# Moving the rotary-embedding add of the attention phase from the Vector engine to the GpSimd queue

A Trainium2 kernel in raw Bass, reviewed for correctness before it was run.

## The reference

~~~python
import numpy as np
import jax
import jax.numpy as jnp
def _softmax(x, axis=-1):
    return jax.nn.softmax(x, axis=axis)
def _gelu(x):
    return jax.nn.gelu(x, approximate=True)
def _silu(x):
    return jax.nn.silu(x)
def _sigmoid(x):
    return jax.nn.sigmoid(x)
def _layernorm(x, axis=-1, eps=1e-05):
    m = jnp.mean(x, axis=axis, keepdims=True)
    v = jnp.var(x, axis=axis, keepdims=True)
    return (x - m) / jnp.sqrt(v + eps)
def _scatter_add(tgt, idx, src, axis=0):
    return tgt.at[idx].add(src)
def _segment_sum(src, seg, n):
    return jax.ops.segment_sum(src, seg, n)
kernel_name = 'mk_adaln_attn_ffn_d1_seqx_r4_f1e08c'
def setup_inputs(seed: int=0):
    np.random.seed(seed)
    _w = jnp.asarray
    def _rec_inputs():
        import jax
        import jax.numpy as jnp
        _rk = jax.random.key(seed)
        x = -7.109e-05 + 0.9999 * jax.random.normal(jax.random.fold_in(_rk, 1), (32, 64, 1024), jnp.float32)
        _lenS = 64 - jax.random.randint(jax.random.fold_in(_rk, 7), (32,), 0, max(1, 64 // 4) + 1, jnp.int32)
        _lenS2 = 64 - jax.random.randint(jax.random.fold_in(_rk, 8), (32,), 0, max(1, 64 // 4) + 1, jnp.int32)
        itok_B_0_15 = jax.random.randint(jax.random.fold_in(_rk, 11), (32,), 0, 16, jnp.int32)
        itok_B_0_7 = jax.random.randint(jax.random.fold_in(_rk, 12), (32,), 0, 8, jnp.int32)
        itok_B_2182_4065 = jax.random.randint(jax.random.fold_in(_rk, 14), (32,), 2182, 4066, jnp.int32)
        return (x, itok_B_0_15, itok_B_0_7, itok_B_2182_4065, _lenS)
    x, itok_B_0_15, itok_B_0_7, itok_B_2182_4065, _lenS = _rec_inputs()
    def _L0_cond_setup():
        import jax, jax.numpy as jnp
        import numpy as np
        B, C, T = (64, 64, 1024)
        S, D = (16, 64)
        key = jax.random.key(seed)
        k1, k2, k3 = jax.random.split(key, 3)
        x = jax.random.normal(k1, (B, C, T), dtype=jnp.float32)
        condition = jax.random.randint(k2, (B,), 0, S, dtype=jnp.int64)
        bound = float(np.sqrt(6.0 / C))
        weights = jax.random.uniform(k3, (S, C, D), dtype=jnp.float32, minval=-bound, maxval=bound)
        return {'x': x, 'condition': condition, 'weights': weights}
    _L0_cond_all = _L0_cond_setup()
    _L0_cond_in = {k: v for k, v in _L0_cond_all.items() if k in ('weights',)}
    del _L0_cond_all
    def _L0_attn_setup():
        import jax, jax.numpy as jnp
        import numpy as np
        import math
        B, S, H = (1, 512, 1024)
        NH, NKV, HD = (32, 8, 128)
        GS = 128
        WBITS = 4
        ZERO = float(2 ** (WBITS - 1))
        THETA = 10000.0
        def _dequant_matmul(x, qw, scales):
            w = (qw.astype(jnp.float32) - ZERO) * jnp.repeat(scales, GS, axis=0)
            return x @ w
        def _rope_tables(seq_len, dtype):
            inv_freq = 1.0 / THETA ** (jnp.arange(0, HD, 2, dtype=jnp.float32) / HD)
            freqs = jnp.arange(seq_len, dtype=jnp.float32)[:, None] * inv_freq
            emb = jnp.concatenate([freqs, freqs], axis=-1)
            return (jnp.cos(emb).astype(dtype), jnp.sin(emb).astype(dtype))
        def _rotate_half(x):
            x1, x2 = jnp.split(x, 2, axis=-1)
            return jnp.concatenate([-x2, x1], axis=-1)
        def _apply_rope(x, cos, sin):
            return x * cos[None, None] + _rotate_half(x) * sin[None, None]
        key = jax.random.key(seed)
        ks = jax.random.split(key, 9)
        small = lambda k, shp: jax.random.uniform(k, shp, jnp.float32) * 0.01 + 0.001
        return {'hidden_states': jax.random.normal(ks[0], (B, S, H), jnp.float32), 'scales_q': small(ks[1], (H // GS, NH * HD)), 'scales_k': small(ks[2], (H // GS, NKV * HD)), 'scales_v': small(ks[3], (H // GS, NKV * HD)), 'scales_o': small(ks[4], (NH * HD // GS, H)), 'qw_q': jax.random.randint(ks[5], (H, NH * HD), 0, 2 ** WBITS, jnp.int32), 'qw_k': jax.random.randint(ks[6], (H, NKV * HD), 0, 2 ** WBITS, jnp.int32), 'qw_v': jax.random.randint(ks[7], (H, NKV * HD), 0, 2 ** WBITS, jnp.int32), 'qw_o': jax.random.randint(ks[8], (NH * HD, H), 0, 2 ** WBITS, jnp.int32)}
    _L0_attn_all = _L0_attn_setup()
    _L0_attn_in = {k: v for k, v in _L0_attn_all.items() if k in ('scales_q', 'scales_k', 'scales_v', 'scales_o', 'qw_q', 'qw_k', 'qw_v', 'qw_o')}
    del _L0_attn_all
    def _L0_cond2_setup():
        import jax, jax.numpy as jnp
        import numpy as np
        SESSION_CHANNELS = [128, 160, 192, 224, 240, 248, 252, 64]
        N_SESS = len(SESSION_CHANNELS)
        B, MAX_C, MAX_T = (16, 64, 1024)
        HID, N_SRC = (128, 64)
        key = jax.random.key(seed)
        ks = jax.random.split(key, 7)
        session_ids = jax.random.randint(ks[0], (B,), 0, N_SESS)
        chan_table = jnp.asarray(SESSION_CHANNELS)
        channel_counts = chan_table[session_ids]
        seq_lens = jax.random.randint(ks[1], (B,), MAX_T // 2, MAX_T + 1)
        x = jax.random.normal(ks[2], (B, MAX_C, MAX_T), jnp.float32)
        cmask = (jnp.arange(MAX_C)[None, :] < channel_counts[:, None]).astype(x.dtype)
        tmask = (jnp.arange(MAX_T)[None, :] < seq_lens[:, None]).astype(x.dtype)
        x = x * cmask[:, :, None] * tmask[:, None, :]
        lim1 = 1.0 / np.sqrt(MAX_C)
        W_sess = jax.random.uniform(ks[3], (N_SESS, MAX_C, HID), jnp.float32, -lim1, lim1)
        b_sess = jax.random.uniform(ks[4], (N_SESS, HID), jnp.float32, -lim1, lim1)
        lim2 = 1.0 / np.sqrt(HID)
        W2 = jax.random.uniform(ks[5], (HID, N_SRC), jnp.float32, -lim2, lim2)
        b2 = jax.random.uniform(ks[6], (N_SRC,), jnp.float32, -lim2, lim2)
        return dict(x=x, session_ids=session_ids, channel_counts=channel_counts, seq_lens=seq_lens, W_sess=W_sess, b_sess=b_sess, W2=W2, b2=b2)
    _L0_cond2_all = _L0_cond2_setup()
    _L0_cond2_in = {k: v for k, v in _L0_cond2_all.items() if k in ('W_sess', 'b_sess', 'W2', 'b2')}
    del _L0_cond2_all
    def _L0_ffn_setup():
        import jax, jax.numpy as jnp
        import numpy as np
        NUM_EXPERTS = 8
        TOP_K = 2
        RANK = 16
        LORA_ALPHA = 32
        SCALING = LORA_ALPHA / RANK
        key = jax.random.key(seed)
        ks = jax.random.split(key, 6)
        B, S, D_IN, D_OUT = (4, 512, 1024, 1024)
        x = jax.random.normal(ks[0], (B, S, D_IN), dtype=jnp.float32)
        W_base = jax.random.normal(ks[1], (D_OUT, D_IN), dtype=jnp.float32) * 0.02
        b_base = jax.random.normal(ks[2], (D_OUT,), dtype=jnp.float32) * 0.02
        W_router = jax.random.normal(ks[3], (NUM_EXPERTS, D_IN), dtype=jnp.float32) * 0.02
        A = jax.random.normal(ks[4], (NUM_EXPERTS, RANK, D_IN), dtype=jnp.float32) * 0.02
        Bm = jax.random.normal(ks[5], (D_OUT, RANK), dtype=jnp.float32) * 0.02
        Bm = jnp.broadcast_to(Bm, (NUM_EXPERTS, D_OUT, RANK)) * jnp.arange(1, NUM_EXPERTS + 1, dtype=jnp.float32)[:, None, None] * 0.2
        return {'x': x, 'W_base': W_base, 'b_base': b_base, 'W_router': W_router, 'A': A, 'B': Bm}
    _L0_ffn_all = _L0_ffn_setup()
    _L0_ffn_in = {k: v for k, v in _L0_ffn_all.items() if k in ('W_base', 'b_base', 'W_router', 'A', 'B')}
    del _L0_ffn_all
    return {'x': x, 'itok_B_0_15': itok_B_0_15, 'itok_B_0_7': itok_B_0_7, 'itok_B_2182_4065': itok_B_2182_4065, '_lenS': _lenS, 'L0_cond_weights': _L0_cond_in['weights'], 'L0_attn_scales_q': _L0_attn_in['scales_q'], 'L0_attn_scales_k': _L0_attn_in['scales_k'], 'L0_attn_scales_v': _L0_attn_in['scales_v'], 'L0_attn_scales_o': _L0_attn_in['scales_o'], 'L0_attn_qw_q': _L0_attn_in['qw_q'], 'L0_attn_qw_k': _L0_attn_in['qw_k'], 'L0_attn_qw_v': _L0_attn_in['qw_v'], 'L0_attn_qw_o': _L0_attn_in['qw_o'], 'L0_cond2_W_sess': _L0_cond2_in['W_sess'], 'L0_cond2_b_sess': _L0_cond2_in['b_sess'], 'L0_cond2_W2': _L0_cond2_in['W2'], 'L0_cond2_b2': _L0_cond2_in['b2'], 'L0_ffn_W_base': _L0_ffn_in['W_base'], 'L0_ffn_b_base': _L0_ffn_in['b_base'], 'L0_ffn_W_router': _L0_ffn_in['W_router'], 'L0_ffn_A': _L0_ffn_in['A'], 'L0_ffn_B': _L0_ffn_in['B']}
def reference(x, itok_B_0_15, itok_B_0_7, itok_B_2182_4065, _lenS, L0_cond_weights, L0_attn_scales_q, L0_attn_scales_k, L0_attn_scales_v, L0_attn_scales_o, L0_attn_qw_q, L0_attn_qw_k, L0_attn_qw_v, L0_attn_qw_o, L0_cond2_W_sess, L0_cond2_b_sess, L0_cond2_W2, L0_cond2_b2, L0_ffn_W_base, L0_ffn_b_base, L0_ffn_W_router, L0_ffn_A, L0_ffn_B):
    import jax
    import jax.numpy as jnp
    def _L0_cond_ref(x, condition, weights):
        import jax, jax.numpy as jnp
        import numpy as np
        B, C, T = (64, 64, 1024)
        S, D = (16, 64)
        W = weights[condition]
        return jnp.einsum('bct,bcd->bdt', x, W)
    def _L0_attn_ref(hidden_states, scales_q, scales_k, scales_v, scales_o, qw_q, qw_k, qw_v, qw_o):
        import jax, jax.numpy as jnp
        import numpy as np
        import math
        B, S, H = (1, 512, 1024)
        NH, NKV, HD = (32, 8, 128)
        GS = 128
        WBITS = 4
        ZERO = float(2 ** (WBITS - 1))
        THETA = 10000.0
        def _dequant_matmul(x, qw, scales):
            w = (qw.astype(jnp.float32) - ZERO) * jnp.repeat(scales, GS, axis=0)
            return x @ w
        def _rope_tables(seq_len, dtype):
            inv_freq = 1.0 / THETA ** (jnp.arange(0, HD, 2, dtype=jnp.float32) / HD)
            freqs = jnp.arange(seq_len, dtype=jnp.float32)[:, None] * inv_freq
            emb = jnp.concatenate([freqs, freqs], axis=-1)
            return (jnp.cos(emb).astype(dtype), jnp.sin(emb).astype(dtype))
        def _rotate_half(x):
            x1, x2 = jnp.split(x, 2, axis=-1)
            return jnp.concatenate([-x2, x1], axis=-1)
        def _apply_rope(x, cos, sin):
            return x * cos[None, None] + _rotate_half(x) * sin[None, None]
        b, s, _ = hidden_states.shape
        q = _dequant_matmul(hidden_states, qw_q, scales_q).reshape(b, s, NH, HD).transpose(0, 2, 1, 3)
        k = _dequant_matmul(hidden_states, qw_k, scales_k).reshape(b, s, NKV, HD).transpose(0, 2, 1, 3)
        v = _dequant_matmul(hidden_states, qw_v, scales_v).reshape(b, s, NKV, HD).transpose(0, 2, 1, 3)
        cos, sin = _rope_tables(s, hidden_states.dtype)
        q = _apply_rope(q, cos, sin)
        k = _apply_rope(k, cos, sin)
        rep = NH // NKV
        k = jnp.repeat(k, rep, axis=1)
        v = jnp.repeat(v, rep, axis=1)
        scores = jnp.einsum('bhqd,bhkd->bhqk', q, k) / math.sqrt(HD)
        causal = jnp.tril(jnp.ones((s, s), dtype=bool))
        scores = jnp.where(causal[None, None], scores, jnp.finfo(scores.dtype).min)
        attn = jax.nn.softmax(scores.astype(jnp.float32), axis=-1).astype(q.dtype)
        ctx = jnp.einsum('bhqk,bhkd->bhqd', attn, v)
        ctx = ctx.transpose(0, 2, 1, 3).reshape(b, s, NH * HD)
        return _dequant_matmul(ctx, qw_o, scales_o)
    def _L0_cond2_ref(x, session_ids, channel_counts, seq_lens, W_sess, b_sess, W2, b2):
        import jax, jax.numpy as jnp
        import numpy as np
        SESSION_CHANNELS = [128, 160, 192, 224, 240, 248, 252, 64]
        N_SESS = len(SESSION_CHANNELS)
        B, MAX_C, MAX_T = (16, 64, 1024)
        HID, N_SRC = (128, 64)
        cmask = (jnp.arange(x.shape[1])[None, :] < channel_counts[:, None]).astype(x.dtype)
        xm = x * cmask[:, :, None]
        W = W_sess[session_ids]
        b = b_sess[session_ids]
        h = jnp.einsum('bct,bch->bht', xm, W) + b[:, :, None]
        h = jax.nn.gelu(h, approximate=False)
        out = jnp.einsum('bht,hs->bst', h, W2) + b2[None, :, None]
        tmask = (jnp.arange(x.shape[2])[None, :] < seq_lens[:, None]).astype(x.dtype)
        return out * tmask[:, None, :]
    def _L0_ffn_ref(x, W_base, b_base, W_router, A, B):
        import jax, jax.numpy as jnp
        import numpy as np
        NUM_EXPERTS = 8
        TOP_K = 2
        RANK = 16
        LORA_ALPHA = 32
        SCALING = LORA_ALPHA / RANK
        bs, seq, d_in = x.shape
        T = bs * seq
        xf = x.reshape(T, d_in)
        base = xf @ W_base.T + b_base
        logits = xf @ W_router.T
        rw, sel = jax.lax.top_k(logits, TOP_K)
        rw = jax.nn.softmax(rw, axis=-1)
        onehot = jax.nn.one_hot(sel, NUM_EXPERTS, dtype=rw.dtype)
        w = jnp.einsum('tk,tke->te', rw, onehot)
        h = jnp.einsum('td,erd->ter', xf, A)
        lora = jnp.einsum('ter,te,eor->to', h, w, B) * SCALING
        return (base + lora).reshape(bs, seq, -1)
    x = x + _L0_attn_ref(_L0_cond_ref(x, itok_B_0_15, L0_cond_weights), L0_attn_scales_q, L0_attn_scales_k, L0_attn_scales_v, L0_attn_scales_o, L0_attn_qw_q, L0_attn_qw_k, L0_attn_qw_v, L0_attn_qw_o)
    x = x + _L0_ffn_ref(_L0_cond2_ref(x, itok_B_0_7, _lenS, itok_B_2182_4065, L0_cond2_W_sess, L0_cond2_b_sess, L0_cond2_W2, L0_cond2_b2), L0_ffn_W_base, L0_ffn_b_base, L0_ffn_W_router, L0_ffn_A, L0_ffn_B)
    return x
_drawn_inputs = setup_inputs
def setup_inputs(seed=0):
    import zlib
    import numpy as np
    out = dict(_drawn_inputs(seed))
    spreads = {}
    factors = {'L0_cond2_b_sess': 5.488,
     'L0_cond2_b2': 2.782,
     'L0_ffn_b_base': 5.362,
     'L0_ffn_W_router': 3.672,
     'L0_ffn_A': 3.523,
     'L0_ffn_B': 3.444}
    for name, (base, spread) in spreads.items():
        noise = np.random.default_rng([zlib.crc32(name.encode()), seed]).standard_normal(out[name].shape)
        drawn = base * np.exp(spread * noise) if base else spread * noise
        out[name] = jnp.asarray(drawn.astype(out[name].dtype))
    for name, factor in factors.items():
        out[name] = (out[name] * factor).astype(out[name].dtype)
    return out
~~~

## The kernel before

This version passed the check below.

Parts that the change does not touch are left out, as marked.

~~~python
import math
from contextlib import ExitStack
import concourse.bass as bass
from concourse import mybir
B, SEQ, H = 32, 64, 1024
TOK = B * SEQ
HD, NH, NKV = 128, 32, 8
REP = NH // NKV
HID, NEXP, RANK = 128, 8, 16
P = 128
KT = H // P
CH = 512
NC = TOK // CH
CB = CH // SEQ
CT = CH // P
NT = TOK // P
UNITS = ("k", 0, 1, 2, 3)
NU = len(UNITS)
LANES = ((0, (0, 2, 4)), (4, (1, 3)))
ROUNDS = 3 * KT
def quanta(r):
    found = []
# ... lines 23 to 27 left out
QUANTA = [q for r in range(ROUNDS) for q in quanta(r)]
NQ = len(QUANTA)
DONE = {q: n + 1 for n, q in enumerate(QUANTA)}
SCALED = {}
# ... lines 32 to 34 left out
NS = len(SCALED)
SLOTS = (3,) * 4 + (2,) * 18 + (0,) * 2
TILE_SLOTS = 6
YT = 2 * CT
ATTEND_AT = (2, 5, 8, 10, 11, 14)
LAST_AT = (0, 3, 9, 12, 15, 20)
VALUES_AT = (18, 20, 22, 23)
V_PIECES, WO_PIECES = 2, 2 * REP
PIECES = V_PIECES + WO_PIECES
INT_PIECES = 2 * NU
INT_BATCHES = ((0, 4), (4, 7), (7, 10))
W_BITS = 11
H_BITS = 14
QKV_DOWN = 2.0 ** -26
P_UP = 2.0 ** 14
TINY = 2.0 ** -100
EXPONENT = 0x7F800000
WB_STATS = 2 * KT
WB_PIECES = 2 * KT
A_PIECES = 2
def build(nc, x, cond_rep, ids_rep, seq_rep, len_rep, cond_w, s_q, s_q_cols, s_k, s_v, s_o, q_q, q_k, q_v, q_o,
# ... lines 56 to 58 left out
    ALU, ACT, X = mybir.AluOpType, mybir.ActivationFunctionType, mybir.AxisListType.X
    MAX = bass.bass_isa.ReduceOp.max
    ds = bass.ds
    ctx = ExitStack()
    with ctx:
        def sb(name, shape, dt):
            return ctx.enter_context(nc.sbuf_tensor(name, shape, dt))
        def pb(name, shape=(P, CH), dt=f32):
            return ctx.enter_context(nc.psum_tensor(name, list(shape), dt))
        def sem(name):
            return ctx.enter_context(nc.semaphore(name))
        y = sb("y", [P, NT, H], f32)
        hid = sb("hid", [P, 2, KT, TOK], f16)
        INT_END = NU * KT * P
        V_END = INT_END + 2 * KT * P
        OUT_END = V_END + 2 * REP * H
        CB_END = OUT_END + 2 * REP * CH
        wts = sb("wts", [P, CB_END + 2 * CH], f16)
        w_int = wts[:, 0:INT_END].rearrange("p (u k n) -> p u k n", u=NU, k=KT)
        w_v = wts[:, INT_END:V_END].rearrange("p (l k n) -> p l k n", l=2, k=KT)
        w_out = wts[:, V_END:OUT_END].rearrange("p (h l n) -> p h l n", h=REP, l=2)
# ... lines 80 to 82 left out
        int_stage = [int_even[:, :], wts[:, CB_END:].bitcast(i32)]
        sc_raw = sb("sc_raw", [P, NU * KT], f32)
        sc_safe = sb("sc_safe", [P, NU * KT], f32)
        sc_inv = sb("sc_inv", [P, NU * KT], f32)
        ratio = sb("ratio", [P, NU * KT], f32)
        work = sb("work", [P, 5632], f32)
        stage = work[:, 0:2048].rearrange("p (s w n) -> p s w n", s=2, w=2)
        w32 = work[:, 2048:3072].rearrange("p (s n) -> p s n", s=2)
        ra = work[:, 3072:4096].rearrange("p (s n) -> p s n", s=2)
        rb = work[:, 4096:4608]
        sm = work[:, 4608:5632].rearrange("p (h b s) -> p h b s", h=2, b=CB)
        qb = sb("qb", [P, 2, 2, CB, 2, SEQ], f16)
        kb = sb("kb", [P, 2, CH], f16)
        vb = sb("vb", [P, 2, CT, HD], f16)
# ... lines 97 to 99 left out
        cbs = [cb, cb_odd]
        rmax = sb("rmax", [P, 2, CB], f32)
        rsum = sb("rsum", [P, 2, CB], f32)
        rinv = sb("rinv", [P, 2, CB], f32)
        cos_t = sb("cos_t", [P, SEQ], f32)
        sin_t = sb("sin_t", [P, SEQ], f32)
# ... lines 106 to 127 left out
        names = """consts_in idx_in stats_in stats2_in wc_zero
# ... lines 129 to 131 left out
                   dq_scaled dq_hi w_ready int_ready sc_raw_in sc_step sc_inv sc_ready
                   u_done u_scaled u_read rope_sum rope_hi qk_ready v_done v_hi v_read
                   scores_done masked rowmaxed shifted exps summed inverted probs probs_hi probs_split
                   tp_done pt_copied pv_done ctx_hi ctx_split o_done y_added wb_read
# ... lines 136 to 140 left out
        S = {n: sem(n) for n in names.split()}
# ... lines 142 to 161 left out
        wstage = sm.rearrange("p h b s -> p h (b s)")
        vm = rb
        lg = vm[:, 0:128].rearrange("p (t e) -> p t e", t=NT)
        le = vm[:, 128:256].rearrange("p (t e) -> p t e", t=NT)
# ... lines 166 to 202 left out
        UNIT_SCALE = {u: col(S4 + {"k": 1, "v": 2}.get(u, 0)) for u in UNITS}
        UNIT_SCALE = [col(S4 + 1)] + [col(S4)] * (NU - 1)
# ... lines 205 to 246 left out
        ACT_CHUNKS = 2
# ... lines 248 to 252 left out
        def _(sp):
# ... lines 254 to 304 left out
            for c in range(NC):
                with sp.Fori(CT * c, CT * (c + 1)) as i:
                    load_cond(sp, i, 0, c)
                    if c >= ACT_CHUNKS:
# ... lines 309 to 319 left out
            for i in range(V_PIECES, PIECES):
                load_piece(0, i)
            with sp.Fori(1, NKV) as g:
                for p in range(INT_PIECES):
                    load_int(g, p)
                    if p == 1:
                        load_scales(g)
                for i in range(PIECES):
                    load_piece(g, i)
            sp.wait_ge(S["w_ready"], PIECES * NKV)
            for k in range(WB_STATS):
                if k >= 2:
                    sp.wait_ge(S["wb_read"], k - 1)
                sp.dma_start(w32[:, k % 2, :], w_base_t[P * (k // 2):P * (k // 2 + 1), CH * (k % 2):CH * (k % 2 + 1)]).then_inc(wb_in[k % 2], 16)
            sp.wait_ge(S["int_ready"], INT_PIECES * NKV)
            sp.dma_start(sidx, ids_rep[0:1, :]).then_inc(S["idx_in"], 16)
            sp.wait_ge(S["idx_in"], 32)
            with sp.Fori(0, NT) as i:
                for odd in range(2):
                    s = sp.value_load(sidx[0:1, ds(i * 2 + odd, 1)], min_val=0, max_val=7)
                    sp.dma_start(ws[SEQ * odd:SEQ * (odd + 1), ds(i, 1), :],
                                 w_sess[ds(s, 1), :, :].rearrange("a c d -> c a d")).then_inc(S["wsess_in"], 16)
            for dst, src in ((b2_t, b2.partition_broadcast(P)), (w2_t, w2), (bs_t, b_sess), (ids_t, ids_rep),
                             (len_t, len_rep), (seq_t, seq_rep), (row_t, row_of), (tt_t, t_of), (tri_t, tri),
                             (id32, ident32), (wr_t, w_router_t.rearrange("(k p) e -> p k e", p=P))):
                sp.dma_start(dst, src).then_inc(S["c2_in"], 16)
            sp.wait_ge(S["qk_ready"], NU * NKV * NC)
            sp.wait_ge(S["wb_read"], WB_STATS)
            at[0] = 2048
            load_stats(a_t.rearrange("(k p) n -> p k n", p=P), 1024, "stats2_in", work)
            load_stats(w_router_t.rearrange("(k p) e -> p k e", p=P), 64, "stats2_in", work)
            load_stats(w2, 64, "stats2_in", work)
            load_stats(w_sess.rearrange("s (q c) d -> (s q) (c d)", q=16), 512, "stats2_in", work)
            load_stats(b_sess.rearrange("s (q d) -> (s q) d", q=16), 8, "stats2_in", work)
            sp.wait_ge(S["probs_split"], 2 * NKV * NC)
            for z in range(WB_PIECES + A_PIECES):
                if z >= 2:
                    sp.wait_ge(S["wf_split"], z - 1)
                dst = wstage[:, z % 2, :]
                if z < A_PIECES:
                    dst = dst.rearrange("p (k n) -> p k n", k=4)
                    src = a_t[CH * z:CH * (z + 1), :].rearrange("(k p) n -> p k n", p=P)
                else:
                    k, n0 = (z - A_PIECES) // 2, 512 * (z % 2)
                    src = w_base_t[P * k:P * (k + 1), n0:n0 + 512]
                sp.dma_start(dst, src).then_inc(wf_in[z % 2], 16)
                if z == 1:
                    sp.wait_ge(S["o_done"], YT * NKV * NC)
                    sp.dma_start(bc_t, b_cat).then_inc(S["bcat_in"], 16)
            sp.wait_ge(S["xf_split"], 2 * NT)
            for n in range(2):
                sp.dma_start(bb[n], b_base[512 * n:512 * (n + 1)].partition_broadcast(P)).then_inc(S["bb_in"], 16)
            for t in range(NT):
                sp.wait_ge(S["result"], 2 * (t + 1))
                sp.dma_start(out[P * t:P * (t + 1), :], y[:, t, :]).then_inc(S["stored"], 16)
            sp.wait_ge(S["stored"], 16 * NT)
        @block.gpsimd
        def _(gp):
            gp.memset(wc, 0.0).then_inc(S["wc_zero"], 1)
            def over_partitions(ready, count, lo, hi, done):
                gp.wait_ge(S[ready], count)
                gp.partition_all_reduce(top[:, lo:hi], stat[:, lo:hi], P, MAX).then_inc(S[done], 1)
            over_partitions("stat_w", 1, T_CW, T_S4 + 4, "top_w")
            for c in range(NC):
                over_partitions("stat_x", c + 1, T_X + c, T_X + c + 1, "top_x")
            over_partitions("stat_wb", 1, T_WB, T_WB + 1, "top_wb")
            over_partitions("stat_c2", 1, T_A, T_W2 + 1, "top_c2")
            over_partitions("stat_c2", 1, T_WS, T_BS + 1, "top_c2")
            over_partitions("stat_x1", 1, T_X1, T_X1 + 1, "top_x1")
            for i in range(NT):
                for kh in range(2):
                    gp.wait_ge(S["src_biased"], 2 * i + kh + 1)
                    tmp = src_tmp[i % 2][kh].rearrange("p (k e s) -> p k e s", e=2, s=SEQ)
                    gp.tensor_tensor(tmp, tmp, tm_t[:, 4 * kh:4 * kh + 4, 2 * i:2 * i + 2].unsqueeze(3).broadcast_to([P, 4, 2, SEQ]),
                                     ALU.mult).then_inc(S["src_ready"], 1)
        @block.vector
        def _(dve):
            chain = [0]
            def link(ins):
                chain[0] += 1
                ins.then_inc(S["scal"], 1)
                dve.wait_ge(S["scal"], chain[0])
            def dequant_scale(g, i):
                slot = i % 2
                dve.wait_ge(staged[slot], 16 * PIECES * g + 32 * (i // 2 + 1))
                need(dve, "w_ready", PIECES * g + (i - 1))
                dve.scalar_tensor_tensor(out=w32[:, slot, :], in0=stage[:, slot, 0, :].bitcast(i32), scalar=-8.0,
                                         in1=stage[:, slot, 1, :], op0=ALU.add, op1=ALU.mult).then_inc(S["dq_scaled"], 1)
            def dequant_split(g, i):
                dve.wait_ge(S["dq_hi"], PIECES * g + (i + 1))
                dve.scalar_tensor_tensor(out=piece_dst(i, 1), in0=w32[:, i % 2, :], scalar=piece_scale(i),
                                         in1=piece_dst(i, 0), op0=ALU.mult, op1=ALU.subtract).then_inc(S["w_ready"], 1)
            def absmax(to, src, axis=X):
                return dve.tensor_reduce(to, src, axis, ALU.max, apply_absolute_value=True)
            def pow2(scale, inverse, of, n, b, bits_up):
                link(dve.tensor_scalar_max(of, of, TINY))
                link(dve.tensor_single_scalar(bits[:, b:b + n], of.bitcast(i32), EXPONENT, ALU.bitwise_and))
                link(dve.tensor_scalar(col(scale, n).bitcast(i32), bits[:, b:b + n], -1.0, float((254 + bits_up) << 23), ALU.mult, ALU.add))
                return dve.tensor_scalar(col(inverse, n), bits[:, b:b + n].bitcast(f32), 2.0 ** -bits_up, None, ALU.mult)
            dve.wait_ge(S["stats_in"], 80)
            at = 0
            for n, size in ((T_CW, 512), (T_S4, 256), (T_S4 + 1, 64), (T_S4 + 2, 64), (T_S4 + 3, 256)):
                last = absmax(stat[:, n:n + 1], raw[:, at:at + size])
                at += size
            last.then_inc(S["stat_w"], 1)
            def scales_inverted(g):
# ... lines 426 to 428 left out
                dve.wait_ge(S["sc_step"], 4 * g + 1)
                for n, lo, hi in ((1, 0, KT), (0, KT, NU * KT)):
                    dve.tensor_scalar(sc_safe[:, lo:hi], sc_inv[:, lo:hi], col(FLOOR + n), col(FLOOR2 + n), ALU.is_lt,
                                      ALU.mult).then_inc(S["sc_step"], 1)
                dve.wait_ge(S["sc_step"], 4 * g + 3)
                dve.tensor_tensor(sc_safe[:, :], sc_safe[:, :], sc_raw[:, :], ALU.add).then_inc(S["sc_step"], 1)
                dve.wait_ge(S["sc_step"], 4 * g + 4)
                dve.reciprocal(sc_inv[:, :], sc_safe[:, :]).then_inc(S["sc_inv"], 1)
            def unit_ratios(g, first, end):
                dve.wait_ge(S["sc_inv"], g + 1)
                to, safe, inv = (t[:, :].rearrange("p (u k) -> p u k", u=NU) for t in (ratio, sc_safe, sc_inv))
                dve.tensor_tensor(to[:, first:end, 0:KT - 1], safe[:, first:end, 0:KT - 1], inv[:, first:end, 1:KT], ALU.mult)
                for u in range(first, end):
# ... lines 442 to 461 left out
            for c in range(NC):
# ... lines 463 to 470 left out
                if c == 0:
                    scales_inverted(0)
                    unit_ratios(0, 0, 3)
                    unit_ratios(0, 3, NU)
                if c + 1 < NC:
                    chunk_scale(c + 1)
# ... lines 477 to 504 left out
                dve.wait_ge(S["scales_ready"], 1)
            def small_operands():
                for n, (dst, src, scale) in enumerate(small_parts()):
                    dve.wait_ge(S["small_hi"], n + 1)
                    dve.scalar_tensor_tensor(out=dst(1), in0=src, scalar=scale, in1=dst(0), op0=ALU.mult,
                                             op1=ALU.subtract).then_inc(S["small_split"], 1)
                dve.tensor_scalar(hot_t, ids_t, row_t[0:NEXP, :], None, ALU.is_equal).then_inc(S["onehot_made"], 1)
                dve.tensor_scalar(cm_t, len_t, row_t, None, ALU.is_gt)
                dve.tensor_tensor(tm_t, seq_t.unsqueeze(1).broadcast_to([P, KT, B]), tt_t.unsqueeze(2).broadcast_to([P, KT, B]),
                                  ALU.is_gt).then_inc(S["masks_made"], 1)
            def mask_sessions():
                dve.wait_ge(S["masks_made"], 1)
                dve.wait_ge(S["wsess_in"], 16 * B)
                dve.tensor_tensor(ws, ws, cm_t.unsqueeze(2).broadcast_to([P, NT, HID]), ALU.mult).then_inc(S["wsess_masked"], 1)
            def tables(t, b):
                return t[:, :].unsqueeze(1).broadcast_to([P, b, SEQ])
            def rope_write(u, part):
                if u == 0:
                    return kb[:, part, :].rearrange("p (b s) -> p b s", b=CB)
                return qb[:, (u - 1) // 2, part, :, (u - 1) % 2, :]
            def rope_sum_of(u):
                return ra[:, u % 2, :].rearrange("p (b s) -> p b s", b=CB)
            def rope_mul(p4, u):
                half = HD // 2
                a, b = rope_sum_of(u), rb[:, :].rearrange("p (b s) -> p b s", b=CB)
                src = unit_bank[u][:, :].rearrange("p (b s) -> p b s", b=CB)
                last = KT * u + KT - 1
                dve.wait_ge(S["u_done"], upto(p4, NQ, DONE[u, KT - 1]))
                need(dve, "qk_ready", upto(p4, NU, max(u - 1, 0)))
                dve.scalar_tensor_tensor(out=a, in0=src, scalar=ratio[:, last:last + 1], in1=tables(cos_t, CB),
                                         op0=ALU.mult, op1=ALU.mult)
                need(dve, "rope_sum", upto(p4, NU, u))
                dve.scalar_tensor_tensor(out=b[0:half], in0=src[half:HD], scalar=ratio[half:HD, last:last + 1],
                                         in1=sin_t[half:HD, :].unsqueeze(1).broadcast_to([half, CB, SEQ]), op0=ALU.mult, op1=ALU.mult)
                dve.scalar_tensor_tensor(out=b[half:HD], in0=src[0:half], scalar=ratio[0:half, last:last + 1],
                                         in1=sin_t[0:half, :].unsqueeze(1).broadcast_to([half, CB, SEQ]), op0=ALU.mult,
                                         op1=ALU.mult).then_inc(S["u_read"], 1)
            def rope_add(p4, u):
                a, b = rope_sum_of(u), rb[:, :].rearrange("p (b s) -> p b s", b=CB)
                dve.wait_ge(S["u_read"], upto(p4, NU, u + 1))
                dve.tensor_tensor(a, a, b, ALU.add).then_inc(S["rope_sum"], 1)
            def rope_split(p4, u):
                dve.wait_ge(S["rope_hi"], upto(p4, NU, u + 1))
                dve.tensor_tensor(rope_write(u, 1), rope_sum_of(u), rope_write(u, 0), ALU.subtract).then_inc(S["qk_ready"], 1)
            def v_split(p4):
                dve.wait_ge(S["v_hi"], upto(p4, 1, 1))
                dve.scalar_tensor_tensor(out=vb[:, 1, :, :].rearrange("p t d -> p (t d)"), in0=shared, scalar=QKV_DOWN,
                                         in1=vb[:, 0, :, :].rearrange("p t d -> p (t d)"), op0=ALU.mult,
                                         op1=ALU.subtract).then_inc(S["v_read"], 1)
            def soft_mask(p4, h):
                dve.wait_ge(S["scores_done"], upto(p4, 2, h + 1))
                need(dve, "probs_split", upto(p4, 2, h - 1))
                dve.scalar_tensor_tensor(out=sm[:, h, :, :], in0=shared.rearrange("p (b s) -> p b s", b=CB),
                                         scalar=col(F_SCORE + p4[1]), in1=tables(mask_t, CB), op0=ALU.mult,
                                         op1=ALU.add).then_inc(S["masked"], 1)
            def soft_max(p4, h):
                dve.wait_ge(S["masked"], upto(p4, 2, h + 1))
                dve.reduce_max(rmax[:, h, :], sm[:, h, :, :], X).then_inc(S["rowmaxed"], 1)
            def soft_shift(p4, h):
                dve.wait_ge(S["rowmaxed"], upto(p4, 2, h + 1))
                dve.tensor_tensor(sm[:, h, :, :], sm[:, h, :, :], rmax[:, h, :].unsqueeze(2).broadcast_to([P, CB, SEQ]),
                                  ALU.subtract).then_inc(S["shifted"], 1)
            def soft_norm(p4, h):
                r = upto(p4, 2, h + 1)
                dve.wait_ge(S["exps"], r)
                dve.reduce_sum(rsum[:, h, :], sm[:, h, :, :], X).then_inc(S["summed"], 1)
                dve.wait_ge(S["summed"], r)
                dve.reciprocal(rinv[:, h, :], rsum[:, h, :]).then_inc(S["inverted"], 1)
                dve.wait_ge(S["inverted"], r)
                dve.scalar_tensor_tensor(out=sm[:, h, :, :], in0=sm[:, h, :, :], scalar=P_UP,
                                         in1=rinv[:, h, :].unsqueeze(2).broadcast_to([P, CB, SEQ]), op0=ALU.mult,
                                         op1=ALU.mult).then_inc(S["probs"], 1)
            def prob_split(p4, h):
                dve.wait_ge(S["probs_hi"], upto(p4, 2, h + 1))
                dve.tensor_tensor(pp[:, 1, :], sm[:, h, :, :].rearrange("p b s -> p (b s)"), pp[:, 0, :],
                                  ALU.subtract).then_inc(S["probs_split"], 1)
            def pt_copy(p4, h):
                dve.wait_ge(S["tp_done"], upto(p4, 2, h + 1))
                need(dve, "pv_done", upto(p4, 2, h))
                dve.tensor_copy(pt[:, :, :, :].rearrange("p l t n -> p (l t n)"),
                                tp[:, :, :, :].rearrange("p l t n -> p (l t n)")).then_inc(S["pt_copied"], 1)
            def ctx_lo(p4, h):
                for e in range(2):
                    dve.wait_ge(S["ctx_hi"], upto(p4, 4, 2 * h + e + 1))
                    last = dve.scalar_tensor_tensor(out=ctx_dst(p4[1], h, e, 1), in0=ctx_src(e), scalar=1.0 / P_UP,
                                                    in1=ctx_dst(p4[1], h, e, 0), op0=ALU.mult, op1=ALU.subtract)
                last.then_inc(S["ctx_split"], 1)
            def add_out(p4, t, last=False):
                c = p4[1] % NC
                i, half = out_tile(t)
                dve.wait_ge(S["o_done"], upto(p4, YT, t + 1))
                dst = y[:, CT * c + i, 512 * half:512 * half + 512]
                dve.scalar_tensor_tensor(out=dst, in0=out_bank[t % 2][:, :], scalar=col(F_OUT + c), in1=dst,
                                         op0=ALU.mult, op1=ALU.add).then_inc(S["y_added"], 1)
                if last:
                    dve.wait_ge(S["y_added"], upto(p4, YT, t + 1))
                    return absmax(x1max[:, YT * c + t:YT * c + t + 1], dst)
            dve.wait_ge(S["consts_in"], 64)
            def step(p4, ahead, out4, between, last=False):
                def out(t):
                    if out4:
                        add_out(out4, t, last)
                rope_mul(p4, 4)
                v_split(p4)
                rope_add(p4, 4)
                between(1)
                out(0)
                soft_mask(p4, 0)
                rope_split(p4, 4)
                soft_max(p4, 0)
                between(3)
                soft_shift(p4, 0)
                out(1)
                soft_norm(p4, 0)
                soft_mask(p4, 1)
                soft_max(p4, 1)
                soft_shift(p4, 1)
                prob_split(p4, 0)
                out(2)
                between(7)
                soft_norm(p4, 1)
                if ahead:
                    rope_mul(ahead, 0)
                    rope_add(ahead, 0)
                pt_copy(p4, 0)
                prob_split(p4, 1)
                out(3)
                between(11)
                if ahead:
                    rope_mul(ahead, 1)
                pt_copy(p4, 1)
                if ahead:
                    rope_add(ahead, 1)
                    rope_split(ahead, 0)
                ctx_lo(p4, 0)
                out(4)
                between(14)
                if ahead:
                    rope_split(ahead, 1)
                    rope_mul(ahead, 2)
                out(5)
                ctx_lo(p4, 1)
                if ahead:
                    rope_add(ahead, 2)
                between(18)
                if ahead:
                    rope_split(ahead, 2)
                out(6)
                between(19)
                if ahead:
                    rope_mul(ahead, 3)
                    rope_add(ahead, 3)
                out(7)
                between(22)
                if ahead:
                    rope_split(ahead, 3)
            def group(g, first=False, last=False):
                def wo_tail(at):
                    if at == 11:
                        dequant_scale(g, 2)
                        dequant_scale(g, 3)
                    elif at == 14:
                        dequant_split(g, 2)
                        dequant_split(g, 3)
                        dequant_scale(g, 4)
                        dequant_scale(g, 5)
                    elif at == 18:
                        dequant_split(g, 4)
                        dequant_split(g, 5)
                    elif at == 22:
                        dequant_scale(g, 6)
                        dequant_scale(g, 7)
                def wo_rest(at):
                    if at == 1:
                        dequant_split(g, 6)
                        dequant_split(g, 7)
                    elif at == 3:
                        dequant_scale(g, 8)
                        dequant_scale(g, 9)
                    elif at == 7:
                        dequant_split(g, 8)
                        dequant_split(g, 9)
                def next_scales(at):
                    if at == 14:
                        scales_inverted(g + 1)
                    elif at == 18:
                        unit_ratios(g + 1, 0, 3)
                def next_values(at):
                    if at == 1:
                        unit_ratios(g + 1, 3, NU)
                    elif at == 7:
                        dequant_scale(g + 1, 0)
                        dequant_scale(g + 1, 1)
                    elif at == 11:
                        dequant_split(g + 1, 0)
                        dequant_split(g + 1, 1)
                def wb_stats(at):
                    if at >= 7:
                        n = (7, 11, 14, 18, 19, 22).index(at)
                        for k in range(3 * n, min(3 * n + 3, WB_STATS)):
                            dve.wait_ge(wb_in[k % 2], 16 * (k // 2 + 1))
                            absmax(wbmax[:, k:k + 1], w32[:, k % 2, :]).then_inc(S["wb_read"], 1)
                def small_between(at):
                    if at == 14:
                        small_stats()
                    elif at == 19:
                        small_scales()
                    elif at == 22:
                        small_operands()
                        mask_sessions()
                for c in range(NC):
                    if last:
                        between = (wo_tail, wo_rest, wb_stats, small_between)[c]
                    else:
                        between = (wo_tail, wo_rest, next_scales, next_values)[c]
                    ahead = (g, c + 1) if c + 1 < NC else (None if last else (g + 1, 0))
                    step((g, c), ahead, None if first and c == 0 else (g, c - 1), between, last and c > 0)
            score_factors()
            for u in range(NU - 1):
                rope_mul((0, 0), u)
                rope_add((0, 0), u)
                rope_split((0, 0), u)
            group(0, first=True)
            with dve.Fori(1, NKV - 1) as g:
                group(g)
            group(NKV - 1, last=True)
            for t in range(YT):
                end = add_out((NKV - 1, NC - 1), t, True)
            end.then_inc(S["x1_maxed"], 1)
            dve.wait_ge(S["x1_maxed"], 1)
            dve.reduce_max(stat[:, T_X1:T_X1 + 1], x1max[:, :], X).then_inc(S["stat_x1"], 1)
            dve.wait_ge(S["bias_done"], 1)
            dve.tensor_copy(bias_t, ex[:, 0:B]).then_inc(S["bias_ready"], 1)
            dve.wait_ge(S["top_x1"], 1)
            m, mx = col(BOUND), col(BOUND_X)
            link(dve.scalar_tensor_tensor(out=m, in0=top[:, T_X1:T_X1 + 1], scalar=float(SEQ), in1=top[:, T_WS:T_WS + 1],
                                          op0=ALU.mult, op1=ALU.mult))
            link(dve.tensor_tensor(m, m, top[:, T_BS:T_BS + 1], ALU.add))
            pow2(SH2, ISH2, m, 1, 0, H_BITS).then_inc(S["h2_scale_ready"], 1)
            dve.wait_ge(S["h2_scale_ready"], 1)
            def h2_lo(i):
                for e in range(2):
                    for th in range(2):
                        dve.wait_ge(S["h2_hi"], 4 * i + 2 * e + th + 1)
                        t = slice(512 * th, 512 * th + 512)
                        dve.scalar_tensor_tensor(out=h2[i % 2][:, 1, e, t], in0=g32[:, e, t], scalar=col(SH2),
                                                 in1=h2[i % 2][:, 0, e, t], op0=ALU.mult, op1=ALU.subtract).then_inc(S["h2_split"], 1)
            def wf_lo(z):
                dve.wait_ge(S["wf_hi"], z + 1)
                dve.scalar_tensor_tensor(out=wf_dst(z, 1), in0=wstage[:, z % 2, :], scalar=wf_scale(z), in1=wf_dst(z, 0),
                                         op0=ALU.mult, op1=ALU.subtract).then_inc(S["wf_split"], 1)
            def source_bias(i):
                if i >= 2:
                    dve.wait_ge(S["xf_split"], 2 * (i - 1))
                for kh in range(2):
                    dve.wait_ge(S["src_done"], 2 * i + kh + 1)
                    dve.scalar_tensor_tensor(out=src_tmp[i % 2][kh].rearrange("p (m s) -> p m s", s=SEQ),
                                             in0=score_bank[kh][:, :].rearrange("p (m s) -> p m s", s=SEQ),
                                             scalar=col(F_SRC), in1=b2_t.unsqueeze(1).broadcast_to([P, 8, SEQ]),
                                             op0=ALU.mult, op1=ALU.add).then_inc(S["src_biased"], 1)
            def source_lo(i):
                for kh in range(2):
# ... lines 767 to 769 left out
            link(dve.scalar_tensor_tensor(out=mx, in0=top[:, T_W2:T_W2 + 1], scalar=float(HID), in1=m, op0=ALU.mult, op1=ALU.mult))
            link(dve.tensor_tensor(mx, mx, stat[:, T_B2:T_B2 + 1], ALU.add))
            link(pow2(SX, ISX, mx, 1, 1, H_BITS))
            link(dve.tensor_tensor(col(F_SRC), col(ISH2), col(ISC2 + 2), ALU.mult))
# ... lines 774 to 806 left out
            step_of(dve.tensor_tensor(q4, q4, tri4, ALU.mult))
            step_of(dve.tensor_tensor(g4, g4, q4, ALU.add))
            step_of(dve.reduce_sum(rk, g4, X))
            dve.wait_ge(S["route_exp"], 1)
# ... lines 811 to 821 left out
            for n in range(2 * NT):
                dst = y[:, n // 2, 512 * (n % 2):512 * (n % 2) + 512]
                dve.wait_ge(S["base_done"], n + 1)
                dve.scalar_tensor_tensor(out=dst, in0=base_bank[n % 4][:, :], scalar=col(F_BASE), in1=dst,
                                         op0=ALU.mult, op1=ALU.add).then_inc(S["base_added"], 1)
                dve.wait_ge(S["base_added"], n + 1)
                dve.tensor_tensor(dst, dst, bb[n % 2], ALU.add).then_inc(S["result"], 1)
        @block.scalar
        def _(act):
# ... lines 831 to 837 left out
            def int_piece(g, p):
# ... lines 839 to 843 left out
                else:
                    act.wait_ge(int_in[p % 2], 16 * NU * g + 16 * (p // 2 + 1 - NU))
                    act.wait_ge(S["u_done"], NQ * NC * g + (DONE[u, 4 * half + 3] - NQ))
                    src = int_stage[p % 2]
# ... lines 848 to 851 left out
            for c in range(ACT_CHUNKS):
                with act.Fori(CT * c, CT * (c + 1)) as i:
                    load_cond(act, i, 1, c)
            for c in range(NC):
# ... lines 856 to 875 left out
            def rope_hi(p4, u):
                a = ra[:, u % 2, :].rearrange("p (b s) -> p b s", b=CB)
                dst = kb[:, 0, :].rearrange("p (b s) -> p b s", b=CB) if u == 0 else qb[:, (u - 1) // 2, 0, :, (u - 1) % 2, :]
                act.wait_ge(S["rope_sum"], upto(p4, NU, u + 1))
                need(act, "scores_done", upto(p4, 2, 0))
                act.activation(dst, a, ACT.Copy).then_inc(S["rope_hi"], 1)
# ... lines 882 to 923 left out
            HI_AT = (11, 14, 18, 22)
            INTS_AT = (5, 9, 9, 13, 13, 17, 17, 21, 21)
# ... lines 926 to 964 left out
            group(0)
            with act.Fori(1, NKV - 1) as g:
                group(g)
            group(NKV - 1, last=True)
            act.wait_ge(S["bias_ready"], 1)
            def wf_hi(z):
# ... lines 971 to 1010 left out
        def _(pe):
            mm = nc.tensor.matmul
            for c in range(NC):
                pe.wait_ge(x_in[c], 16)
                pe.wait_ge(wc_in[c], 16 * CB)
                for k in range(KT):
                    n = c * KT + k
# ... lines 1018 to 1023 left out
            PARTS = ((0, 0), (0, 1), (1, 0))
            def quantum(p4, u, j):
                g, c = p4
                if j == 0:
                    need(pe, "u_read", upto(p4, NU, (-1, 0, -2, 1, 2)[u]))
                else:
                    pe.wait_ge(S["u_scaled"], upto(p4, NS, SCALED[u, j - 1]))
# ... lines 1031 to 1049 left out
            def scores(p4, h):
                if h == 0:
                    pe.wait_ge(S["v_read"], upto(p4, 1, 1))
                else:
                    pe.wait_ge(S["masked"], upto(p4, 2, 1))
                pe.wait_ge(S["qk_ready"], upto(p4, NU, (3, 5)[h]))
                for b in range(CB):
                    for lq, lk in PARTS:
                        last = mm(shared[:, SEQ * b:SEQ * (b + 1)], qb[:, h, lq, b, :, :].rearrange("p h s -> p (h s)"),
# ... lines 1059 to 1133 left out
            group(0, first=True)
            with pe.Fori(1, NKV - 1) as g:
                group(g)
            group(NKV - 1, last=True)
            for m in range(YT * TILE_SLOTS):
                out_slot((NKV - 1, NC - 1), m)
            pe.wait_ge(S["onehot_made"], 1)
            pe.wait_ge(S["y_added"], YT * NC * NKV - 2)
            mm(ex[:, 0:B], bs_t, hot_t, start=True, stop=True).then_inc(S["bias_done"], 1)
            pe.wait_ge(S["wsess_masked"], 1)
            def hidden2(i):
                for e in range(2):
                    rows = slice(SEQ * e, SEQ * (e + 1))
                    if i == 0 and e == 1:
                        pe.wait_ge(S["y_added"], YT * NC * NKV)
                    for th in range(2):
                        if i:
# ... lines 1151 to 1225 left out
def kernel(x, itok_B_0_15, itok_B_0_7, itok_B_2182_4065, _lenS, L0_cond_weights, L0_attn_scales_q,
           L0_attn_scales_k, L0_attn_scales_v, L0_attn_scales_o, L0_attn_qw_q, L0_attn_qw_k, L0_attn_qw_v,
           L0_attn_qw_o, L0_cond2_W_sess, L0_cond2_b_sess, L0_cond2_W2, L0_cond2_b2, L0_ffn_W_base,
           L0_ffn_b_base, L0_ffn_W_router, L0_ffn_A, L0_ffn_B):
    import numpy as np
    import concourse.bacc as bacc
    from concourse.bass_utils import run_bass_kernel_spmd
    def lay(a):
# ... lines 1234 to 1242 left out
    arrays = {
# ... lines 1244 to 1249 left out
        "sq_d": lay(L0_attn_scales_q),
        "sqc_d": lay(np.concatenate([np.asarray(L0_attn_scales_k).reshape(KT, NKV, 1, HD),
                                     np.asarray(L0_attn_scales_q).reshape(KT, NKV, REP, HD)], 2).transpose(1, 3, 2, 0)).reshape(NKV * HD, NU * KT),
        "sk_d": lay(L0_attn_scales_k), "sv_d": lay(L0_attn_scales_v),
        "so_d": lay(L0_attn_scales_o),
# ... lines 1255 to 1266 left out
    args = [nc.dram_tensor(n, a.shape, mybir.dt.from_np(a.dtype), kind="ExternalInput").ap() for n, a in arrays.items()]
    out = nc.dram_tensor("out_d", (TOK, H), mybir.dt.float32, kind="ExternalOutput").ap()
# ... lines 1269 to 1272 left out
~~~

## The change

The rotary step forms two products on the Vector engine, one in `ra` and one in `rb`, and then adds them before the fp16 high/low split. GpSimd is nearly idle during attention, so the 160 adds move there as a loop over 32 chunk steps and five units. Each add waits on `u_read` and posts `rope_sum`. The Vector engine loses one instruction and one completion wait per unit, while the ScalarE and Vector consumers keep their existing semaphores.

~~~diff
--- before.py
+++ after.py
@@ -381,8 +381,12 @@
                 gp.partition_all_reduce(top[:, lo:hi], stat[:, lo:hi], P, MAX).then_inc(S[done], 1)
             over_partitions("stat_w", 1, T_CW, T_S4 + 4, "top_w")
             for c in range(NC):
                 over_partitions("stat_x", c + 1, T_X + c, T_X + c + 1, "top_x")
+            with gp.Fori(0, NC * NKV) as s:
+                for u in range(NU):
+                    gp.wait_ge(S["u_read"], s * NU + (u + 1))
+                    gp.tensor_tensor(ra[:, u % 2, :], ra[:, u % 2, :], rb[:, :], ALU.add).then_inc(S["rope_sum"], 1)
             over_partitions("stat_wb", 1, T_WB, T_WB + 1, "top_wb")
             over_partitions("stat_c2", 1, T_A, T_W2 + 1, "top_c2")
             over_partitions("stat_c2", 1, T_WS, T_BS + 1, "top_c2")
             over_partitions("stat_x1", 1, T_X1, T_X1 + 1, "top_x1")
@@ -538,12 +542,8 @@
                                          in1=sin_t[half:HD, :].unsqueeze(1).broadcast_to([half, CB, SEQ]), op0=ALU.mult, op1=ALU.mult)
                 dve.scalar_tensor_tensor(out=b[half:HD], in0=src[0:half], scalar=ratio[0:half, last:last + 1],
                                          in1=sin_t[0:half, :].unsqueeze(1).broadcast_to([half, CB, SEQ]), op0=ALU.mult,
                                          op1=ALU.mult).then_inc(S["u_read"], 1)
-            def rope_add(p4, u):
-                a, b = rope_sum_of(u), rb[:, :].rearrange("p (b s) -> p b s", b=CB)
-                dve.wait_ge(S["u_read"], upto(p4, NU, u + 1))
-                dve.tensor_tensor(a, a, b, ALU.add).then_inc(S["rope_sum"], 1)
             def rope_split(p4, u):
                 dve.wait_ge(S["rope_hi"], upto(p4, NU, u + 1))
                 dve.tensor_tensor(rope_write(u, 1), rope_sum_of(u), rope_write(u, 0), ALU.subtract).then_inc(S["qk_ready"], 1)
             def v_split(p4):
@@ -605,9 +605,8 @@
                     if out4:
                         add_out(out4, t, last)
                 rope_mul(p4, 4)
                 v_split(p4)
-                rope_add(p4, 4)
                 between(1)
                 out(0)
                 soft_mask(p4, 0)
                 rope_split(p4, 4)
@@ -624,18 +623,16 @@
                 between(7)
                 soft_norm(p4, 1)
                 if ahead:
                     rope_mul(ahead, 0)
-                    rope_add(ahead, 0)
                 pt_copy(p4, 0)
                 prob_split(p4, 1)
                 out(3)
                 between(11)
                 if ahead:
                     rope_mul(ahead, 1)
                 pt_copy(p4, 1)
                 if ahead:
-                    rope_add(ahead, 1)
                     rope_split(ahead, 0)
                 ctx_lo(p4, 0)
                 out(4)
                 between(14)
@@ -643,18 +640,15 @@
                     rope_split(ahead, 1)
                     rope_mul(ahead, 2)
                 out(5)
                 ctx_lo(p4, 1)
-                if ahead:
-                    rope_add(ahead, 2)
                 between(18)
                 if ahead:
                     rope_split(ahead, 2)
                 out(6)
                 between(19)
                 if ahead:
                     rope_mul(ahead, 3)
-                    rope_add(ahead, 3)
                 out(7)
                 between(22)
                 if ahead:
                     rope_split(ahead, 3)
@@ -721,9 +715,8 @@
                     step((g, c), ahead, None if first and c == 0 else (g, c - 1), between, last and c > 0)
             score_factors()
             for u in range(NU - 1):
                 rope_mul((0, 0), u)
-                rope_add((0, 0), u)
                 rope_split((0, 0), u)
             group(0, first=True)
             with dve.Fori(1, NKV - 1) as g:
                 group(g)
~~~

## The check

The check is the build for the chip, then a run in the instruction-level simulator with its race detector on. The run must end, and the outputs must be finite and agree with the reference within bounds. The ways it can end:

A. it passes
B. a data race: two accesses to the same memory (SBUF, PSUM or DRAM) that nothing orders, a PSUM bank conflict among them
C. a semaphore race: a wait that different increments can meet, or an increment or clear that is not ordered with a wait and can change what the wait sees
D. deadlock or hang: instructions wait on each other for ever, whether the build finds the cycle, the simulator stops, or the run times out
E. NaN or inf turns up in an output or on the way
F. wrong values: finite, but they differ from the reference by more than the check allows
G. a read of memory that was never written or still holds another tile's data, or an access out of bounds
H. the build refuses the kernel: no space, an operand or instruction that the hardware rules do not allow, or a check of the builder such as low-precision accumulation
I. the chip stops the program with an error

## The review, before the run

**Counts.** `NC * NKV` is 4 × 8 = 32 trips and `NU` is 5, so GpSimd waits for `u_read` 1 to 160 and posts `rope_sum` 160 times. DVE runs `rope_mul` four times up front. Each of the 32 steps then does unit 4, and 31 of them do units 0 to 3 of the next chunk: 4 + 32 + 124 = 160. The unit order matches, and each semaphore has one producer.

**`rb`.** DVE writes both halves, and the second write posts `u_read`. GpSimd then reads. The next overwrite sits behind `need(dve, "rope_sum", upto(p4, NU, u))`, which now waits on GpSimd. Safe. Posting on the last of several DVE writes is already relied on across engines, by `stat_w` and `ctx_split`.

**`ra`.** The chain is GpSimd add, `rope_sum`, ScalarE `rope_hi`, DVE `rope_split`, `qk_ready`. Reuse of `ra[:, u % 2]` waits for `max(u - 1, 0)` splits of the chunk, which covers unit u-2. The later `stats2_in` loads over this area wait for `qk_ready` = 160. Safe.

**Deadlock.** The loop sits after `top_x`, which DVE needs only before the rope work. `top_wb` and `top_c2` now come after `u_read` 160. That count is reached at the first call of the last step, while `small_stats` and `small_scales` run at its points 14 and 19. The adds depend on nothing but `u_read`. No cycle is visible.

**Legality and numerics.** `ra[:, u % 2, :]` and `rb[:, :]` are [128, 512] fp32 in SBUF with no PSUM operand. The sum is the same fp32 add. The `tensor_tensor` form is already used on this queue.

**What the deleted wait also ordered.** `rope_add` contained `dve.wait_ge(S["u_read"], upto(p4, NU, u + 1))`. Besides guarding the add, this was the point where DVE learned that its own `rope_mul` had finished. `rope_mul` reads `ratio[:, last:last + 1]` as a per-partition scalar, and `unit_ratios(g + 1, ...)` rewrites `ratio` on the same engine.

- At c = 3, `between(1)` calls `unit_ratios(g + 1, 3, NU)`. It used to follow `rope_add(p4, 4)`; now it follows `rope_mul(p4, 4)` and `v_split`. Unit 4 reads column 39, which belongs to the rewritten units. `v_split` waits on `v_hi`. ScalarE must post that before `rope_hi` of unit 4, or the old order would have deadlocked, so it proves nothing about this `rope_mul`.
- At c = 2, `between(18)` calls `unit_ratios(g + 1, 0, 3)`. It used to follow `rope_add(ahead, 2)`. Now only `add_out` (on `o_done`) and `ctx_lo` (on `ctx_hi`) separate it from `rope_mul(ahead, 2)`, which reads column 23. PE's visible `u_read` needs for that chunk reach only two units, so these waits do not cover the third.

The visible `unit_ratios` wait is `sc_inv`, posted by `scales_inverted` at point 14, before `rope_mul(ahead, 2)`. It does not help either. The write of the last column is in lines not shown, and a wait there would close the gap.

**Does a same-engine write after read count?** The kernel treats it as needing a semaphore elsewhere. `dequant_scale` waits on `w_ready` before rewriting `w32`, which DVE's own `dequant_split` read. `soft_mask` waits on `probs_split`, and the old `rb` reuse waited on DVE's own `rope_sum`. This suggests the detector does not accept program order alone. On the chip the in-order queue would probably give right values, so a failure would be a race report rather than wrong numbers.

**Least trusted place:** the `ratio` rewrite in `unit_ratios` against the preceding `rope_mul`, first reached in group 0 at c = 2, point 18.

Chances: A 0.38, B 0.54, C 0.02, D 0.02, E 0.005, F 0.01, G 0.005, H 0.015, I 0.005.

Forecast: B.

## The result

The version failed with a data race.

~~~text
RaceCondition: Single-core race (core 0)
WRITE(ratio) without proper synchronization with prior op READ(ratio) which is DVE instruction #254, but this WRITE is only synchronized with DVE instructions through #252.
Prior Instruction I-1306 : DVE TensorScalarPtr wait:S[qk_ready]>=16 out=[dt.float32@work_set+3072:[[5632, 128], [1, 512]]] in=[dt.float32@ex_set:[[512, 128], [1, 512]], dt.float32@ratio_set+23:[[40, 128], [1, 1]], dt.float32@cos_t_set:[[64, 128], [0, 8], [1, 64]]] op0=AluOpType.mult reverse0=False op1=AluOpType.mult reverse1=False apply_transpose=False is_tensor_scalar_addr=False is_scalar_tensor_tensor=True is_tensor_tensor_scan=False negate_second_output=False 
Current Instruction I-1320 : DVE TensorScalarPtr out=[dt.float32@ratio_set+23:[[40, 128], [1, 1]]] in=[dt.float32@sc_safe_set+23:[[40, 128], [1, 1]], dt.float32@sc_set+4:[[80, 128], [1, 1]]] op0=AluOpType.mult reverse0=False op1=AluOpType.bypass reverse1=False apply_transpose=False is_tensor_scalar_addr=False is_scalar_tensor_tensor=False is_tensor_tensor_scan=False negate_second_output=False  update:S[sc_ready]++1
~~~

## The repair

A later version passed the same check. Against the failing version:

~~~diff
--- before.py
+++ after.py
@@ -434,18 +434,19 @@
                 for n, lo, hi in ((1, 0, KT), (0, KT, NU * KT)):
                     dve.tensor_scalar(sc_safe[:, lo:hi], sc_inv[:, lo:hi], col(FLOOR + n), col(FLOOR2 + n), ALU.is_lt,
                                       ALU.mult).then_inc(S["sc_step"], 1)
                 dve.wait_ge(S["sc_step"], 4 * g + 3)
                 dve.tensor_tensor(sc_safe[:, :], sc_safe[:, :], sc_raw[:, :], ALU.add).then_inc(S["sc_step"], 1)
                 dve.wait_ge(S["sc_step"], 4 * g + 4)
                 dve.reciprocal(sc_inv[:, :], sc_safe[:, :]).then_inc(S["sc_inv"], 1)
             def unit_ratios(g, first, end):
                 dve.wait_ge(S["sc_inv"], g + 1)
+                need(dve, "u_read", NU * NC * g + (end - NU))
                 to, safe, inv = (t[:, :].rearrange("p (u k) -> p u k", u=NU) for t in (ratio, sc_safe, sc_inv))
                 dve.tensor_tensor(to[:, first:end, 0:KT - 1], safe[:, first:end, 0:KT - 1], inv[:, first:end, 1:KT], ALU.mult)
                 for u in range(first, end):
                     last = dve.tensor_scalar(to[:, u, KT - 1:KT], safe[:, u, KT - 1:KT], UNIT_SCALE[u], None, ALU.mult)
                 last.then_inc(S["sc_ready"], 1)
             def chunk_max(c):
                 dve.wait_ge(x_in[c], 16)
                 absmax(stat[:, T_X + c:T_X + c + 1], y[:, CT * c:CT * (c + 1), :].rearrange("p i n -> p (i n)")).then_inc(S["stat_x"], 1)
             def chunk_scale(c):
~~~

## Why

**The fault.** The change deletes `rope_add` from the Vector engine. That function held two things: the add, which moved to GpSimd, and `dve.wait_ge(S["u_read"], upto(p4, NU, u + 1))`. The wait was also the point at which the Vector engine's later instructions became ordered after its own `rope_mul`. GpSimd now waits on `u_read`, and the Vector engine gets that order back only at a later wait, such as `rope_split` on `rope_hi` or the following unit's `rope_mul` on `rope_sum`.

`rope_mul` reads `ratio[:, last:last + 1]`, with `last = KT * u + KT - 1`. `unit_ratios` rewrites the same column for the next group. Where `unit_ratios` runs before any such wait for the unit, the write is unordered with the read.

**The message, by arithmetic.** The reader waits on `S[qk_ready]>=16`. `rope_mul` asks for `upto(p4, NU, max(u - 1, 0))`. With chunk 3 of group 0 and unit 2 that is 5 × 3 + 1 = 16. Its column is 8 × 2 + 7 = 23, as in `ratio_set+23`. Its output at `work_set+3072` is `ra` slot 0, which is unit 2 % 2. So it is the first product of `rope_mul(ahead, 2)`, in the step with c = 2 of group 0.

The writer has `ratio_set+23` as output and carries `update:S[sc_ready]++1`. It is the last `tensor_scalar` of `unit_ratios(g + 1, 0, 3)`, called from `between(18)` in the same step.

The code order there is:

- `between(14)`, which ends with the `reciprocal` that posts `sc_inv`;
- `rope_split(ahead, 1)`;
- `rope_mul(ahead, 2)`;
- `out(5)`;
- `ctx_lo(p4, 1)`;
- `between(18)`.

`unit_ratios` waits on `sc_inv`, which reaches only that `reciprocal`. If the tool numbers engine instructions alone, then with #254 as the first product, #253 is `rope_split(ahead, 1)` and #252 is the `reciprocal`. This agrees with "through #252", though the numbering rule is not shown.

Columns 7 and 15 were rewritten just before and drew no report. `rope_split(ahead, 0)` and `rope_split(ahead, 1)` had already waited on `rope_hi`, which follows GpSimd's add and therefore those units' `u_read`. `rope_split(ahead, 2)` and `rope_mul(ahead, 3)` come only after `between(18)`.

**A second place.** At c = 3, `between(1)` calls `unit_ratios(g + 1, 3, NU)` after `rope_mul(p4, 4)` and before `rope_split(p4, 4)`. Column 39 has the same shape of exposure. The tool reported the earlier place, so no run shows this one.

**The repair.** One line is added to `unit_ratios`: `need(dve, "u_read", NU * NC * g + (end - NU))`. For group 1 with `end` = 3 it asks for 20 − 2 = 18, which is the post of unit 2 in chunk 3. With `end` = 5 it asks for 20, the post of unit 4. These are the values the deleted `rope_add(ahead, 2)` and `rope_add(p4, 4)` waited for.

This cures the missing order: the rewrite cannot start before the products have completed. It cannot block, because the posts come earlier in the same queue. For g = 0 the argument is −2 or 0. The body of `need` is left out, but other calls to it also pass non-positive values.

Nothing else in the repair differs. The GpSimd loop, the reuse of `ra` and `rb`, and the counts of `u_read` and `rope_sum` were kept and passed, so they have no part in the fault.

**Not settled.** The evidence does not show whether column 39 would have been reported on its own, or whether the computed values were ever wrong.

## On a chip

Probably only the checker objects: the read precedes the write in one in-order queue with several Vector instructions between them, so the old ratio would be read first. The Trainium skill's page "VectorE: DVE Perf Modes" measures stale data for a same-engine read after write without a semaphore, but it gives no measurement of a write after a read, so harm on a chip is neither shown nor ruled out.

## The review in hindsight

The review was right and named the exact spot: "the `ratio` rewrite in `unit_ratios` against the preceding `rope_mul`, first reached in group 0 at c = 2, point 18." The deciding step was to ask what else the deleted wait had ordered, besides the add it stood in front of. It then tested the waits that remain after `rope_mul` at the two places, namely `o_done`, `ctx_hi`, `v_hi` and `sc_inv`. Its remark that `sc_inv` is posted before `rope_mul(ahead, 2)` fits the tool's "through #252".

It also inferred correctly, from the kernel's own habits, that same-engine order would not satisfy the detector: `dequant_scale` waits on `w_ready`, and the old `rb` reuse waited on `rope_sum`. Much of its 0.38 for a pass is fair, since the write of column 23 lay in lines left out.

One short step was not written down. `rope_split` is where the order now returns to the Vector engine at the latest, so comparing each `rope_split` with each `unit_ratios` call separates units 0, 1 and 3, which it covers, from units 2 and 4, which would need some other wait.

## What to carry to other kernels

When an instruction moves to another engine and its wait goes with it, list everything that wait ordered on the old engine, including later rewrites of operands that earlier instructions only read. Small per-partition scalar operands such as `ratio` are easy to overlook, because the moved instruction does not touch them. For each later write, find the first remaining wait that leads back to the last reader, and check that it comes before the write in code order. Program order on one engine did not satisfy this race detector for a write after a read.
